# A change to a kernel

A Trainium2 kernel in raw Bass. Each change is traced through the code before it is run; then its result is given, and at the end why.

## The inputs

From the reference program:

~~~python
kernel_name = 'mk_gnn_ffn_d1_gnn_r8_a0ba56'
_drawn_inputs = setup_inputs
def setup_inputs(seed: int=0):
    np.random.seed(seed)
    _w = jnp.asarray
    def _rec_inputs():
        import jax
        import jax.numpy as jnp
        _gk = jax.random.key(seed)
        x = -6.415e-05 + 1 * jax.random.normal(jax.random.fold_in(_gk, 1), (1250, 512), jnp.float32)
        _s = jax.random.randint(jax.random.fold_in(_gk, 2), (10000,), 0, 1250, jnp.int32)
        _d = jax.random.randint(jax.random.fold_in(_gk, 3), (10000,), 0, 1250, jnp.int32)
        _loop = jnp.arange(1250, dtype=jnp.int32)
        src = jnp.concatenate([_s, _d, _loop])
        dst = jnp.concatenate([_d, _s, _loop])
        _o = jnp.argsort(dst, stable=True)
        src = src[_o]
        dst = dst[_o]
        edge_attr_512 = -8.16379e-05 + 0.999858 * jax.random.normal(jax.random.fold_in(_gk, 12), (21250, 512), jnp.float32)
        return (x, src, dst, edge_attr_512)
    x, src, dst, edge_attr_512 = _rec_inputs()
    def _L0_gnn_setup():
        import jax, jax.numpy as jnp
        import numpy as np
        N_NODES = 2500
        N_EDGES = 25000
        N_SEG = 16
        EXTENT = 32
        N_PATHS = 64
        OP_SIZE = N_SEG * EXTENT
        key = jax.random.key(seed)
        k1, k2, k3, k4, k5, k6 = jax.random.split(key, 6)
        x_nodes = jax.random.normal(k1, (N_NODES, OP_SIZE), dtype=jnp.float32)
        x_edges = jax.random.normal(k2, (N_EDGES, OP_SIZE), dtype=jnp.float32)
        path_coeffs = jax.random.normal(k3, (N_PATHS,), dtype=jnp.float32)
        src = jax.random.randint(k4, (N_EDGES,), 0, N_NODES, dtype=jnp.int64)
        dst = jax.random.randint(k5, (N_EDGES,), 0, N_NODES, dtype=jnp.int64)
        path_indices = jax.random.randint(k6, (N_PATHS, 3), 0, N_SEG, dtype=jnp.int64)
        return {'x_nodes': x_nodes, 'x_edges': x_edges, 'path_coeffs': path_coeffs, 'src': src, 'dst': dst, 'path_indices': path_indices}
    _L0_gnn_all = _L0_gnn_setup()
    _L0_gnn_in = {k: v for k, v in _L0_gnn_all.items() if k in ('path_coeffs', 'path_indices')}
    del _L0_gnn_all
    def _L0_ffn_setup():
        import jax, jax.numpy as jnp
        import numpy as np
        FP8_MAX = 448.0
        K, N = (512, 512)
        key = jax.random.key(seed)
        kx, kw = jax.random.split(key)
        x = jax.random.normal(kx, (8, 1024, K), dtype=jnp.float32)
        weight = jax.random.normal(kw, (K, N), dtype=jnp.float32) * 0.02
        return {'x': x, 'weight': weight}
    _L0_ffn_all = _L0_ffn_setup()
    _L0_ffn_in = {k: v for k, v in _L0_ffn_all.items() if k in ('weight',)}
    del _L0_ffn_all
    return {'x': x, 'src': src, 'dst': dst, 'edge_attr_512': edge_attr_512, 'L0_gnn_path_coeffs': _L0_gnn_in['path_coeffs'], 'L0_gnn_path_indices': _L0_gnn_in['path_indices'], 'L0_ffn_weight': _L0_ffn_in['weight']}
def setup_inputs(seed=0):
    import zlib
    import numpy as np
    out = dict(_drawn_inputs(seed))
    spreads = {}
    factors = {}
    for name, (base, spread) in spreads.items():
        noise = np.random.default_rng([zlib.crc32(name.encode()), seed]).standard_normal(out[name].shape)
        drawn = base * np.exp(spread * noise) if base else spread * noise
        out[name] = jnp.asarray(drawn.astype(out[name].dtype))
    for name, factor in factors.items():
        out[name] = (out[name] * factor).astype(out[name].dtype)
    return out
~~~

## The kernel

This version passes the check below. Parts that the changes do not touch are left out, as marked.

~~~python
import concourse.bass as bass
from concourse import mybir
from concourse.alu_op_type import AluOpType as ALU
from contextlib import ExitStack
NODES, EDGES, DIM, PATHS = 1250, 21250, 512, 64
SEGS, EXT = 16, 32
P = 128
QUARTERS, EIGHTH = 4, 8
QCOLS = SEGS * EIGHTH
WIN = 32
WIN_TILES, GROUP_TILES = 3, 12
GROUP_WINS = GROUP_TILES // WIN_TILES
FULL_TILES = EDGES // P
TAIL = EDGES - FULL_TILES * P
GROUPS = -(-(FULL_TILES + 1) // GROUP_TILES)
TILES = GROUPS * GROUP_TILES
WINS = TILES // WIN_TILES
PAIRS = GROUPS // 2
MAIN_TILES = 10
CHUNK = 16
CHUNKS = PATHS // CHUNK
BODY_CHUNKS = 2 * CHUNKS
AHEAD = 1
GEN_PASSES = -(-NODES // WIN)
# ... lines 25 to 30 stand in the diff
            ident_c, cols_c, elem_c, out):
    fp32, bf16, i32 = mybir.dt.float32, mybir.dt.bfloat16, mybir.dt.int32
    ACT = mybir.ActivationFunctionType
    AX = mybir.AxisListType.X
    ctx = ExitStack()
    with ctx:
        def sb(name, shape, dt=fp32):
            return ctx.enter_context(nc.sbuf_tensor(name, shape, dt))
        def pb(name, shape, dt=fp32):
            return ctx.enter_context(nc.psum_tensor(name, shape, dt))
        def sem(name):
            return ctx.enter_context(nc.semaphore(name))
        xn_dram = nc.dram_tensor("xn_dram", [NODES, DIM], fp32, kind="Internal").ap()
        table = nc.dram_tensor("sum_table", [QUARTERS, TABLE_ROWS, QCOLS], fp32, kind="Internal").ap()
        x1 = [sb(f"x1_{b}", [P, GROUP_TILES, DIM]) for b in range(2)]
        x2 = [sb(f"x2_{b}", [P, GROUP_TILES, DIM]) for b in range(2)]
        prod = [sb(f"prod_{s}", [P, GROUP_TILES, CHUNK, EXT]) for s in range(2)]
        onehot = [sb(f"onehot_{b}", [P, GROUP_TILES, WIN]) for b in range(2)]
        src_slot = [sb(f"src_slot_{b}", [P, GROUP_TILES], i32) for b in range(2)]
        sums = [sb(f"sums_{s}", [P, GROUP_WINS, CHUNK * EIGHTH]) for s in range(2)]
        sums_T = [sb(f"sums_T_{s}", [P, GROUP_WINS, P]) for s in range(2)]
        rows = [sb(f"rows_{b}", [P, GROUP_WINS, QCOLS]) for b in range(2)]
        src_sb = sb("src_sb", [P, TILES], i32)
        dst_sb = sb("dst_sb", [P, TILES], i32)
        dst_f = sb("dst_f", [P, TILES])
        rel_near = sb("rel_near", [P, TILES])
        rel_far = sb("rel_far", [P, TILES])
        outside = sb("outside", [P, TILES])
        above = sb("above", [P, TILES])
        outside_n = sb("outside_n", [P, 1])
        far_flag = sb("far_flag", [1, 1], i32)
        row_near = sb("row_near", [1, WINS], i32)
        row_far_f = sb("row_far_f", [1, WINS])
        row_far = sb("row_far", [1, WINS], i32)
        paths_sb = sb("paths_sb", [1, PATHS, 3], i32)
        off_a = sb("off_a", [1, PATHS])
        packed_f = sb("packed_f", [1, PATHS])
        packed = sb("packed", [1, PATHS], i32)
        i3_sb = sb("i3_sb", [P, CHUNKS], i32)
        coef_sb = sb("coef_sb", [P, CHUNKS])
        i3_col = sb("i3_col", [P, CHUNKS])
        combine = sb("combine", [P, CHUNKS, QCOLS])
        ident = sb("ident", [P, P])
        ident_b = sb("ident_b", [P, P], bf16)
        cols = sb("cols", [P, P])
        elem = sb("elem", [P, 2])
        ones = sb("ones", [P, P])
        zeros = sb("zeros", [P, QCOLS])
        stats = sb("stats", [P, NT, 6])
        mv = sb("mv", [P, NT, 2])
        var_e = sb("var_e", [P, NT])
        std = sb("std", [P, NT])
        inv = sb("inv", [P, NT])
        quot = sb("quot", [P, NT])
# ... lines 85 to 90 stand in the diff
        scale = sb("scale", [P, 2])
        scale_inv = sb("scale_inv", [P, 2])
        out_scale = sb("out_scale", [P, 1])
        nodes0 = prod[0][:, :, :, :].rearrange("p t q e -> p (t q e)")[:, 0:NT * DIM]\
            .rearrange("p (t c) -> p t c", c=DIM)
        normed0 = prod[1][:, :, :, :].rearrange("p t q e -> p (t q e)")[:, 0:NT * DIM]\
            .rearrange("p (t c) -> p t c", c=DIM)
# ... lines 98 to 104 stand in the diff
            .bitcast(bf16).rearrange("p (t k c) -> p t k c", k=4, c=P)
        res = normed0
        acc = [pb(f"acc_{s}", [P, GROUP_WINS, CHUNK * EIGHTH]) for s in range(2)]
# ... lines 108 to 118 stand in the diff
        s_var = sem("s_var")
        s_std = sem("s_std")
        s_normed = sem("s_normed")
        s_normed_out = sem("s_normed_out")
        s_dstf = sem("s_dstf")
# ... lines 124 to 129 stand in the diff
        s_zero = sem("s_zero")
        s_x1 = [sem(f"s_x1_{b}") for b in range(2)]
        s_x2 = [sem(f"s_x2_{b}") for b in range(2)]
        s_src = sem("s_src")
        s_onehot = [sem(f"s_onehot_{b}") for b in range(2)]
        s_prod = [sem(f"s_prod_{s}") for s in range(2)]
        s_scattered = [sem(f"s_scattered_{s}") for s in range(2)]
        s_sums = [sem(f"s_sums_{s}") for s in range(2)]
        s_turned = [sem(f"s_turned_{s}") for s in range(2)]
        s_sums_T = [sem(f"s_sums_T_{s}") for s in range(2)]
        s_combined = [sem(f"s_combined_{b}") for b in range(2)]
        s_rows = [sem(f"s_rows_{b}") for b in range(2)]
        s_added = [sem(f"s_added_{b}") for b in range(2)]
        s_rows_free = [sem(f"s_rows_free_{b}") for b in range(2)]
        s_far = sem("s_far")
# ... lines 145 to 158 stand in the diff
        s_mm = sem("s_mm")
        s_res = sem("s_res")
        s_out = sem("s_out")
        block = ctx.enter_context(nc.Block())
        def branch_on(eng, near, far):
            flag = eng.alloc_register("flag")
            eng.load(flag, far_flag[0:1, 0:1])
            with eng.If_eq(flag, 0):
                near()
            with eng.Else():
                with eng.Fori(0, GEN_PASSES) as p:
                    far(p)
# ... lines 171 to 184 stand in the diff
                             edges[bass.ds(row, MAIN_TILES * P), :].rearrange("(t p) c -> p t c", p=P))\
                    .then_inc(s_x2[b], 16)
                if not tail:
                    sp.dma_start(x2[b][:, MAIN_TILES:GROUP_TILES, :],
                                 edges[bass.ds(row + MAIN_TILES * P, 2 * P), :]
                                 .rearrange("(t p) c -> p t c", p=P)).then_inc(s_x2[b], 16)
                else:
                    sp.dma_start(x2[b][:, MAIN_TILES:GROUP_TILES, :],
                                 edges[EDGES - P:EDGES, :].rearrange("(o p) c -> p o c", o=1)
# ... lines 194 to 201 stand in the diff
                        load(2 * it + b, b)
                with sp.Fori(1, PAIRS - 1) as it:
                    step(it)
# ... lines 205 to 220 stand in the diff
                sp.dma_start(out[t * P:t * P + n, :], res[0:n, t, :]).then_inc(s_out, 16)
            sp.wait_ge(s_out, 16 * NT)
        @block.gpsimd
        def _(pool):
            def take_wait():
                pool.sem_inc(s_waited_pool, 1)
            def indices(g, b):
                nc.gpsimd.tensor_copy(src_slot[b][:, :], src_sb[:, bass.ds(g * GROUP_TILES, GROUP_TILES)])\
                    .then_inc(s_src, 1)
            def gather(n, it, b):
                pool.wait_ge(s_src, (n * PAIRS + it) * 2 + (b + 1))
                take_wait()
                for t in range(GROUP_TILES):
                    nc.gpsimd.indirect_dma_start(
                        out=x1[b][:, t, :], out_offset=None, in_=xn_dram,
                        in_offset=bass.IndirectOffsetOnAxis(ap=src_slot[b][:, t:t + 1], axis=0))\
                        .then_inc(s_x1[b], 16)
# ... lines 238 to 243 stand in the diff
                    pool.dma_start(table[:, bass.ds(row, WIN), :], rows[b][:, w, :], accum_op=ALU.add)\
                        .then_inc(s_added[b], 16)
                    pool.wait_ge(s_added[b], k * (16 * GROUP_WINS) + 16 * (w + 1))
                    if w < GROUP_WINS - 1:
                        take_wait()
                pool.sem_inc(s_rows_free[b], 1)
            def edge_pass(n, row_of, regs):
                for b in range(2):
                    indices(b, b)
                    gather(n, 0, b)
                with pool.Fori(1, PAIRS) as it:
                    for b in range(2):
                        k = n * PAIRS + it
                        pool.wait_ge(s_prod[1], AHEAD + k * CHUNKS + (2 * b - 2))
                        take_wait()
                        indices(2 * it + b, b)
                        gather(n, it, b)
                        add_rows(n, it - 1, b, row_of, regs)
                for b in range(2):
                    add_rows(n, PAIRS - 1, b, row_of, regs)
            for b in range(2):
                pool.sem_inc(s_rows_free[b], AHEAD)
            nc.gpsimd.memset(zeros[:, :], 0.0).then_inc(s_zero, 1)
# ... lines 267 to 282 stand in the diff
                    .then_inc(s_far, 1)
                pool.wait_ge(s_far, p * 3 + 4)
                take_wait()
                nc.gpsimd.tensor_copy(row_far[:, :], row_far_f[:, :]).then_inc(s_far, 1)
                pool.wait_ge(s_far, p * 3 + 5)
            branch_on(pool, near, far)
            pool.nop().then_inc(s_table_done, 1)
        @block.vector
        def _(dve):
            chain = [0]
            def link(ins):
# ... lines 294 to 358 stand in the diff
            link(nc.vector.tensor_scalar(i3_col[:, :], i3_sb[:, :], float(EIGHTH), elem[:, 0:1], ALU.mult, ALU.add))
            for c in range(CHUNKS):
# ... lines 361 to 368 stand in the diff
                                    apply_absolute_value=True).then_inc(s_wmax, 1)
            dve.wait_ge(s_mxT, 1)
# ... lines 371 to 378 stand in the diff
                nc.vector.tensor_tensor(
                    onehot[b][:, :, :],
                    rel[:, bass.ds(g * GROUP_TILES, GROUP_TILES)].rearrange("p (t o) -> p t o", o=1)
                    .broadcast_to((P, GROUP_TILES, WIN)),
                    cols[:, 0:WIN].rearrange("p (o n) -> p o n", o=1).broadcast_to((P, GROUP_TILES, WIN)),
                    ALU.is_equal).then_inc(s_onehot[b], 1)
            def load_paths(c):
                for h in range(2):
                    dve.load(regs[16 * h:16 * h + 16], packed[0:1, c * CHUNK + 16 * h:c * CHUNK + 16 * h + 16])
            def edge_pass(n, rel):
                with dve.Fori(0, PAIRS) as it:
                    k = n * PAIRS + it
                    for b in range(2):
                        load_paths(0)
                        dve.wait_ge(s_x1[b], k * (16 * GROUP_TILES) + 16 * GROUP_TILES)
                        dve.wait_ge(s_x2[b], k * 32 + 32)
                        for c in range(CHUNKS):
                            s = c % 2
                            dve.wait_ge(s_scattered[s], AHEAD + k * CHUNKS + (2 * b + c // 2))
                            if c == 0:
                                windows(rel, 2 * it + b, b)
                            for q in range(CHUNK):
                                r = regs[(c % 2) * CHUNK + q]
                                dve.reg_alu(ra, r, 0xFFFF, ALU.bitwise_and)
                                dve.reg_alu(rb, r, 16, ALU.logical_shift_right)
                                a = dve.snap(ra, min_val=0, max_val=DIM - EXT)
                                bb = dve.snap(rb, min_val=0, max_val=DIM - EXT)
                                last = nc.vector.tensor_tensor(prod[s][:, :, q, :], x1[b][:, :, bass.ds(a, EXT)],
                                                               x2[b][:, :, bass.ds(bb, EXT)], ALU.mult)
                            last.then_inc(s_prod[s], 1)
                            if c == 1:
                                load_paths(2)
            def far(p):
                dve.wait_ge(s_far, p * 3 + 2)
                dve.sem_inc(s_waited_dve, 1)
# ... lines 414 to 460 stand in the diff
                with act.Fori(0, PAIRS) as it:
                    k = n * PAIRS + it
                    for c in range(BODY_CHUNKS + 1):
                        s = c % 2
                        if c >= 1:
                            act.wait_ge(s_turned[1 - s], k * CHUNKS + ((c - 1) // 2 + 1))
                            nc.scalar.activation(sums_T[1 - s][:, :, :], turn[1 - s][:, :, :], ACT.Copy)\
                                .then_inc(s_sums_T[1 - s], 1)
                        if c < BODY_CHUNKS:
                            act.wait_ge(s_scattered[s], AHEAD + k * CHUNKS + (c // 2 + 1))
                            nc.scalar.activation(sums[s][:, :, :], acc[s][:, :, :], ACT.Copy).then_inc(s_sums[s], 1)
                        if c in (CHUNKS, 2 * CHUNKS):
                            b = c // CHUNKS - 1
                            act.wait_ge(s_combined[b], k + 1)
# ... lines 475 to 485 stand in the diff
                pe.sem_inc(s_scattered[s], AHEAD)
            pe.wait_ge(s_dstf, 1)
            nc.tensor.matmul(small[:, 0:WINS], ones[0:1, :], dst_f[0:1, 0:TILES:WIN_TILES], start=True, stop=True)\
                .then_inc(s_base, 1)
            pe.wait_ge(s_outside, 1)
            nc.tensor.matmul(small[0:1, 64:65], outside_n[:, :], ones[:, 0:1], start=True, stop=True)\
                .then_inc(s_outside_sum, 1)
            pe.wait_ge(s_const, 16 * 3)
            def spread_max(k, n):
                pe.wait_ge(s_wmax, n)
                nc.tensor.transpose(small[0:1, 128:256], mx[:, k:k + 1], ident[:, :]).then_inc(s_mxT, 1)
# ... lines 497 to 505 stand in the diff
                    pe.wait_ge(s_onehot[b], k + 1)
                pe.wait_ge(s_prod[s], AHEAD + k * CHUNKS + (2 * b + c // 2 + 1))
                pe.wait_ge(s_sums[s], AHEAD + k * CHUNKS + (2 * b + c // 2))
                for t in range(GROUP_TILES):
                    for q in range(QUARTERS):
                        last = nc.tensor.matmul(acc[s][32 * q:32 * q + 32, t // WIN_TILES, :], onehot[b][:, t, :],
                                                prod[s][:, t, :, EIGHTH * q:EIGHTH * q + EIGHTH],
                                                start=(t == 0), stop=(t == GROUP_TILES - 1),
                                                skip_group_check=True)
                last.then_inc(s_scattered[s], 1)
            def turn_chunk(k, c):
                s = c % 2
                pe.wait_ge(s_sums[s], AHEAD + k * CHUNKS + (c // 2 + 1))
                pe.wait_ge(s_sums_T[s], AHEAD + k * CHUNKS + c // 2)
                for w in range(GROUP_WINS):
                    last = nc.tensor.transpose(turn[s][:, w, :], sums[s][:, w, :], ident[:, :])
                last.then_inc(s_turned[s], 1)
            def combine_chunk(k, c):
                s, b, cc = c % 2, c // CHUNKS, c % CHUNKS
                pe.wait_ge(s_sums_T[s], AHEAD + k * CHUNKS + (c // 2 + 1))
                if cc == 0:
                    pe.wait_ge(s_rows[b], AHEAD + k)
                for w in range(GROUP_WINS):
                    last = nc.tensor.matmul(comb[b][:, w, :], sums_T[s][:, w, :], combine[:, cc, :],
                                            start=(cc == 0 and w == 0), stop=(cc == CHUNKS - 1),
                                            skip_group_check=True)
                if cc == CHUNKS - 1:
                    last.then_inc(s_combined[b], 1)
            def edge_pass(n):
                with pe.Fori(0, PAIRS) as it:
                    k = n * PAIRS + it
                    for c in range(BODY_CHUNKS + 1):
                        if c >= 1:
                            turn_chunk(k, c - 1)
                        if c < BODY_CHUNKS:
                            scatter(k, c // CHUNKS, c % CHUNKS)
                        if c >= 1:
# ... lines 543 to 564 stand in the diff
    from concourse.bass_utils import run_bass_kernel_spmd
    x, src, dst, edges, coef, paths, weight = (np.asarray(a) for a in (
        x, src, dst, edge_attr_512, L0_gnn_path_coeffs, L0_gnn_path_indices, L0_ffn_weight))
    order = np.concatenate([np.arange(FULL_TILES * P)] + [np.arange(EDGES - P, EDGES)] * 2)
    elem = np.stack([np.arange(P) % EIGHTH, np.where(np.arange(P) < P - TAIL, -1e5, 0.0)], 1)
    arrays = {
        "x": x,
        "x_quarters": x.reshape(NODES, SEGS, QUARTERS, EIGHTH).transpose(2, 0, 1, 3).reshape(QUARTERS, NODES, QCOLS),
        "edges": edges,
        "src_t": src[order].reshape(TILES, P).T,
        "dst_t": dst[order].reshape(TILES, P).T,
        "paths": paths,
        "i3_rep": np.repeat(paths[:, 2].reshape(CHUNKS, CHUNK), EIGHTH, 1).T,
        "coef_rep": np.repeat(coef.reshape(CHUNKS, CHUNK), EIGHTH, 1).T,
        "weight_q": weight.reshape(SEGS, QUARTERS, EIGHTH, SEGS, QUARTERS, EIGHTH).transpose(1, 0, 2, 4, 3, 5)
        .reshape(QUARTERS, P, DIM),
# ... lines 581 to 588 left out
    out = nc.dram_tensor("out", (NODES, DIM), mybir.dt.float32, kind="ExternalOutput").ap()
    gnn_ffn(nc, **aps, out=out)
    r = run_bass_kernel_spmd(nc, [arrays], core_ids=[0])
    return np.ascontiguousarray(r.results[0]["out"].reshape(NODES, QUARTERS, SEGS, EIGHTH).transpose(0, 2, 1, 3)
                                .reshape(NODES, DIM))
~~~

## The check

Each version is built for the chip and then run in the instruction-level simulator with its race detector on. The run must end, and the outputs must be finite and agree with the reference within bounds. A version can fail by a data race, a semaphore race, a deadlock, NaN or inf, wrong values, a read of memory that it has not written, or a refusal by the build. The simulator fills memory that was never written with NaN and refuses most reads of bytes that still belong to an earlier tile.

## Change 1, to the kernel above

~~~diff
--- before.py
+++ after.py
@@ -25,6 +25,9 @@
 TABLE_ROWS = NODES + WIN
 NT = 10
 LAST = NODES - (NT - 1) * P
+HALF = NT // 2
+PAIR = 2
+NPAIRS = NT // PAIR
 FP8_MAX = 448.0
 F32_ROUND = 1.5 * 2.0 ** 20
 def gnn_ffn(nc, x, x_quarters, edges, src_t, dst_t, paths, i3_rep, coef_rep, weight_q,
@@ -85,6 +88,8 @@
         rstd = sb("rstd", [P, NT])
         wq = sb("wq", [P, QUARTERS, DIM], bf16)
         mx = sb("mx", [P, 2])
+        mx_tile = sb("mx_tile", [P, NT])
+        shift = sb("shift", [P, NT])
         mx_all = sb("mx_all", [1, 2])
         mx_bc = sb("mx_bc", [P, 2])
         mx_inv = sb("mx_inv", [P, 2])
@@ -98,7 +103,7 @@
         w_sb, w_tmp, w_exp = (sb(name, [P, QUARTERS, DIM])[:, :, :] for name in ("w_sb", "w_tmp", "w_exp"))
         nodes1 = x1[0][:, 0:NT, :]
         y = x2[0][:, 0:NT, :]
-        tmp = x2[1][:, 0:NT, :]
+        expo = x2[1][:, 0:NT, :]
         yq = prod[0][:, :, :, :].rearrange("p t q e -> p (t q e)")[:, 0:NT * DIM // 2]\
             .bitcast(bf16).rearrange("p (t c) -> p t c", c=DIM)
         yqT = prod[0][:, :, :, :].rearrange("p t q e -> p (t q e)")[:, NT * DIM // 2:NT * DIM]\
@@ -108,11 +113,14 @@
         turn = [pb(f"turn_{s}", [P, GROUP_WINS, P]) for s in range(2)]
         comb = [pb(f"comb_{b}", [P, GROUP_WINS, QCOLS]) for b in range(2)]
         small = pb("small", [P, 512])
-        turn_b = [turn[s][:, :, :].rearrange("p w c -> p (w c)")[:, 0:2 * P].bitcast(bf16)
-                  .rearrange("p (q c) -> p q c", q=QUARTERS) for s in range(2)]
+        turn_b = [turn[s][:, :, :].rearrange("p w c -> p (w c)").bitcast(bf16)
+                  .rearrange("p (t q c) -> p t q c", t=PAIR, q=QUARTERS) for s in range(2)]
+        ffn_out = [t[:, :, :].rearrange("p a b -> p (a b)") for t in (*comb, *acc)]
         s_const = sem("s_const")
-        s_nodes = sem("s_nodes")
-        s_idx = sem("s_idx")
+        s_nodes = [sem(f"s_nodes_{h}") for h in range(2)]
+        s_dst = sem("s_dst")
+        s_src_in = sem("s_src_in")
+        s_paths = sem("s_paths")
         s_weight = sem("s_weight")
         s_init = sem("s_init")
         s_dve = sem("s_dve")
@@ -124,6 +132,7 @@
         s_base = sem("s_base")
         s_outside = sem("s_outside")
         s_outside_sum = sem("s_outside_sum")
+        s_flag = sem("s_flag")
         s_ready = sem("s_ready")
         s_combine = sem("s_combine")
         s_table_init = sem("s_table_init")
@@ -145,14 +154,18 @@
         s_waited_pool = sem("s_waited_pool")
         s_waited_dve = sem("s_waited_dve")
         s_table_done = sem("s_table_done")
-        s_pass = sem("s_pass")
-        s_back = sem("s_back")
+        s_back = [sem(f"s_back_{h}") for h in range(2)]
         s_zrow = sem("s_zrow")
         s_wmax = sem("s_wmax")
         s_mxT = sem("s_mxT")
         s_mx1 = sem("s_mx1")
         s_mxb = sem("s_mxb")
-        s_idb = sem("s_idb")
+        s_norm = sem("s_norm")
+        s_y = sem("s_y")
+        s_xscale = sem("s_xscale")
+        s_v = sem("s_v")
+        s_expo = sem("s_expo")
+        s_magic = sem("s_magic")
         s_yq = sem("s_yq")
         s_yT = sem("s_yT")
         s_yTc = sem("s_yTc")
@@ -171,14 +184,12 @@
             eng.nop()
         @block.sync
         def _(sp):
-            sp.dma_start(nodes0[:, 0:NT - 1, :],
-                         x[0:(NT - 1) * P, :].rearrange("(t p) c -> p t c", p=P)).then_inc(s_nodes, 16)
+            sp.dma_start(nodes0[:, 0:HALF, :],
+                         x[0:HALF * P, :].rearrange("(t p) c -> p t c", p=P)).then_inc(s_nodes[0], 16)
+            sp.dma_start(nodes0[:, HALF:NT - 1, :],
+                         x[HALF * P:(NT - 1) * P, :].rearrange("(t p) c -> p t c", p=P)).then_inc(s_nodes[1], 16)
             sp.wait_ge(s_zrow, 1)
-            sp.dma_start(nodes0[0:LAST, NT - 1, :], x[(NT - 1) * P:NODES, :]).then_inc(s_nodes, 16)
-            sp.dma_start(table[:, 0:NODES, :], x_quarters).then_inc(s_table_init, 16)
-            sp.wait_ge(s_zero, 1)
-            for q in range(QUARTERS):
-                sp.dma_start(table[q, NODES:TABLE_ROWS, :], zeros[0:WIN, :]).then_inc(s_table_init, 16)
+            sp.dma_start(nodes0[0:LAST, NT - 1, :], x[(NT - 1) * P:NODES, :]).then_inc(s_nodes[1], 16)
             def load(g, b, tail=False):
                 row = g * (GROUP_TILES * P)
                 sp.dma_start(x2[b][:, 0:MAIN_TILES, :],
@@ -194,8 +205,9 @@
                                  .broadcast_to((P, 2, DIM))).then_inc(s_x2[b], 16)
             def edge_pass(n):
                 sp.wait_ge(s_prod[1], n * (PAIRS * CHUNKS) + AHEAD)
-                for b in range(2):
-                    load(b, b)
+                load(0, 0)
+                sp.wait_ge(s_normed_out, 16 * 3)
+                load(1, 1)
                 def step(it):
                     for b in range(2):
                         sp.wait_ge(s_prod[1], AHEAD + (n * PAIRS + it) * CHUNKS + (2 * b - 2))
@@ -205,16 +217,16 @@
                 for b in range(2):
                     sp.wait_ge(s_prod[1], AHEAD + (n * PAIRS + PAIRS - 1) * CHUNKS + (2 * b - 2))
                     load(GROUPS - 2 + b, b, tail=(b == 1))
-            sp.wait_ge(s_ready, 1)
+            sp.wait_ge(s_flag, 1)
             branch_on(sp, lambda: edge_pass(0), edge_pass)
             sp.wait_ge(s_table_done, 1)
-            for q in range(QUARTERS):
-                sp.dma_start(nodes1[:, 0:NT - 1, q * QCOLS:(q + 1) * QCOLS],
-                             table[q, 0:(NT - 1) * P, :].rearrange("(t p) c -> p t c", p=P)).then_inc(s_back, 16)
-            sp.wait_ge(s_zrow, 2)
-            for q in range(QUARTERS):
-                sp.dma_start(nodes1[0:LAST, NT - 1, q * QCOLS:(q + 1) * QCOLS],
-                             table[q, (NT - 1) * P:NODES, :]).then_inc(s_back, 16)
+            for t in range(NT):
+                n = P if t < NT - 1 else LAST
+                if t == NT - 1:
+                    sp.wait_ge(s_zrow, 2)
+                sp.dma_start(nodes1[0:n, t, :].rearrange("p (q c) -> p q c", q=QUARTERS),
+                             table[:, t * P:t * P + n, :].rearrange("q p c -> p q c"))\
+                    .then_inc(s_back[t // HALF], 16)
             for t in range(NT):
                 sp.wait_ge(s_res, t + 1)
                 n = P if t < NT - 1 else LAST
@@ -238,6 +250,7 @@
             def add_rows(n, it, b, row_of, regs):
                 pool.load(regs, row_of[0:1, bass.ds((2 * it + b) * GROUP_WINS, GROUP_WINS)])
                 k = n * PAIRS + it
+                pool.wait_ge(s_table_init, 16 * (1 + QUARTERS))
                 pool.wait_ge(s_rows[b], AHEAD + k + 1)
                 for w in range(GROUP_WINS):
                     row = pool.snap(regs[w], min_val=0, max_val=TABLE_ROWS - WIN)
@@ -267,16 +280,15 @@
             nc.gpsimd.memset(row_far_f[:, :], 0.0).then_inc(s_far, 1)
             pool.wait_ge(s_far, 1)
             nc.gpsimd.tensor_copy(row_far[:, :], row_far_f[:, :]).then_inc(s_far, 1)
-            pool.wait_ge(s_idx, 16 * 2)
-            pool.wait_ge(s_const, 16 * 3)
-            pool.wait_ge(s_ready, 1)
+            pool.wait_ge(s_src_in, 16)
+            pool.wait_ge(s_flag, 1)
             pool.wait_ge(s_far, 2)
-            pool.wait_ge(s_normed_out, 16 * 2)
-            pool.wait_ge(s_table_init, 16 * (1 + QUARTERS))
+            pool.wait_ge(s_normed_out, 16 * 3)
             regs = [pool.alloc_register(f"row_{w}") for w in range(GROUP_WINS)]
             def near():
                 edge_pass(0, row_near, regs)
             def far(p):
+                pool.wait_ge(s_ready, 1)
                 edge_pass(p, row_far, regs)
                 nc.gpsimd.tensor_scalar(rel_far[:, :], rel_far[:, :], float(-WIN), None, ALU.add).then_inc(s_far, 1)
                 nc.gpsimd.tensor_scalar(row_far_f[:, :], row_far_f[:, :], float(WIN), None, ALU.add)\
@@ -294,65 +306,72 @@
                 chain[0] += 1
                 ins.then_inc(s_dve, 1)
                 dve.wait_ge(s_dve, chain[0])
-            def layer_stats(nodes, t):
-                link(nc.vector.bn_stats(stats[:, t, :], nodes[:, t, :]))
-                nc.vector.bn_aggr(mv[:, t, :], stats[:, t, :]).then_inc(s_dve, 1)
-                chain[0] += 1
-            def rstd_of(k):
+            def layer_stats(nodes, h):
+                tiles = range(h * HALF, (h + 1) * HALF)
+                first = chain[0]
+                for t in tiles:
+                    chain[0] += 1
+                    nc.vector.bn_stats(stats[:, t, :], nodes[:, t, :]).then_inc(s_dve, 1)
+                for i, t in enumerate(tiles):
+                    dve.wait_ge(s_dve, first + i + 1)
+                    chain[0] += 1
+                    nc.vector.bn_aggr(mv[:, t, :], stats[:, t, :]).then_inc(s_dve, 1)
                 dve.wait_ge(s_dve, chain[0])
-                nc.vector.tensor_scalar(var_e[:, :], mv[:, :, 1], 1e-5, None, ALU.add).then_inc(s_var, 1)
+                nc.vector.tensor_scalar(var_e[:, h * HALF:(h + 1) * HALF], mv[:, h * HALF:(h + 1) * HALF, 1],
+                                        1e-5, None, ALU.add).then_inc(s_var, 1)
+            def rstd_of(h, k):
+                cs = slice(h * HALF, (h + 1) * HALF)
                 dve.wait_ge(s_std, k)
-                link(nc.vector.reciprocal(inv[:, :], std[:, :]))
-                link(nc.vector.tensor_tensor(quot[:, :], var_e[:, :], inv[:, :], ALU.mult))
-                link(nc.vector.tensor_tensor(quot[:, :], quot[:, :], std[:, :], ALU.add))
-                link(nc.vector.tensor_scalar(quot[:, :], quot[:, :], 0.5, None, ALU.mult))
-                link(nc.vector.reciprocal(rstd[:, :], quot[:, :]))
+                link(nc.vector.reciprocal(inv[:, cs], std[:, cs]))
+                link(nc.vector.tensor_tensor(quot[:, cs], var_e[:, cs], inv[:, cs], ALU.mult))
+                link(nc.vector.tensor_tensor(quot[:, cs], quot[:, cs], std[:, cs], ALU.add))
+                link(nc.vector.tensor_scalar(quot[:, cs], quot[:, cs], 0.5, None, ALU.mult))
+                link(nc.vector.reciprocal(rstd[:, cs], quot[:, cs]))
             def fp8_scale(k):
                 link(nc.vector.tensor_scalar(mx_bc[:, k:k + 1], small[:, k:k + 1], 1e-12, None, ALU.max))
                 link(nc.vector.reciprocal(mx_inv[:, k:k + 1], mx_bc[:, k:k + 1]))
                 link(nc.vector.tensor_scalar(scale[:, k:k + 1], mx_inv[:, k:k + 1], FP8_MAX, None, ALU.mult))
                 link(nc.vector.reciprocal(scale_inv[:, k:k + 1], scale[:, k:k + 1]))
-            def to_fp8(src, t1, t2, dst, k):
-                link(nc.vector.tensor_scalar(t1, src, scale[:, k:k + 1], FP8_MAX, ALU.mult, ALU.min))
-                link(nc.vector.tensor_scalar(t1, t1, -FP8_MAX, None, ALU.max))
-                link(nc.vector.tensor_scalar(t2.bitcast(i32), t1.bitcast(i32), 0x7F800000, None, ALU.bitwise_and))
-                link(nc.vector.tensor_scalar(t2, t2, 2.0 ** -6, F32_ROUND, ALU.max, ALU.mult))
-                link(nc.vector.tensor_tensor(t1, t1, t2, ALU.add))
-                return nc.vector.tensor_tensor(dst, t1, t2, ALU.subtract)
-            for s in range(2):
-                dve.sem_inc(s_prod[s], AHEAD)
+            def weight_to_fp8():
+                link(nc.vector.tensor_scalar(w_tmp, w_sb, scale[:, 1:2], FP8_MAX, ALU.mult, ALU.min))
+                link(nc.vector.tensor_scalar(w_tmp, w_tmp, -FP8_MAX, None, ALU.max))
+                link(nc.vector.tensor_scalar(w_exp.bitcast(i32), w_tmp.bitcast(i32), 0x7F800000, None,
+                                             ALU.bitwise_and))
+                link(nc.vector.tensor_scalar(w_exp, w_exp, 2.0 ** -6, F32_ROUND, ALU.max, ALU.mult))
+                link(nc.vector.tensor_tensor(w_tmp, w_tmp, w_exp, ALU.add))
+                nc.vector.tensor_tensor(wq[:, :, :], w_tmp, w_exp, ALU.subtract).then_inc(s_wmax, 1)
             nc.vector.memset(nodes0[96:P, NT - 1, :], 0.0).then_inc(s_zrow, 1)
             link(nc.vector.memset(ones[:, :], 1.0))
-            dve.wait_ge(s_idx, 16 * 2)
+            dve.wait_ge(s_dst, 16)
             nc.vector.tensor_copy(dst_f[:, :], dst_sb[:, :]).then_inc(s_dstf, 1)
-            dve.wait_ge(s_nodes, 32)
-            for t in range(NT):
-                layer_stats(nodes0, t)
-            rstd_of(1)
-            for t in range(NT):
-                last = nc.vector.tensor_scalar(normed0[:, t, :], nodes0[:, t, :], mv[:, t, 0:1], rstd[:, t:t + 1],
-                                               ALU.subtract, ALU.mult)
-            last.then_inc(s_normed, 1)
-            dve.wait_ge(s_const, 16 * 3)
             dve.wait_ge(s_base, 1)
             link(nc.vector.tensor_tensor(rel_near[:, :].rearrange("p (w t) -> p w t", t=WIN_TILES),
                                          dst_f[:, :].rearrange("p (w t) -> p w t", t=WIN_TILES),
                                          small[:, 0:WINS].rearrange("p (w o) -> p w o", o=1)
                                          .broadcast_to((P, WINS, WIN_TILES)), ALU.subtract))
-            link(nc.vector.tensor_copy(row_near[:, :], small[0:1, 0:WINS]))
-            link(nc.vector.tensor_scalar(outside[:, :], rel_near[:, :], 0.0, None, ALU.is_lt))
+            nc.vector.tensor_copy(row_near[:, :], small[0:1, 0:WINS])
+            nc.vector.tensor_scalar(outside[:, :], rel_near[:, :], 0.0, None, ALU.is_lt)
             link(nc.vector.tensor_scalar(above[:, :], rel_near[:, :], float(WIN - 1), None, ALU.is_gt))
             link(nc.vector.tensor_tensor(outside[:, :], outside[:, :], above[:, :], ALU.add))
             nc.vector.reduce_sum(outside_n[:, :], outside[:, :], AX).then_inc(s_outside, 1)
-            dve.wait_ge(s_outside, 1)
+            dve.wait_ge(s_outside_sum, 1)
+            nc.vector.tensor_copy(far_flag[:, :], small[0:1, 64:65]).then_inc(s_flag, 1)
+            for h in range(2):
+                dve.wait_ge(s_nodes[h], 16 * (h + 1))
+                layer_stats(nodes0, h)
+                rstd_of(h, h + 1)
+                for t in range(h * HALF, (h + 1) * HALF):
+                    last = nc.vector.tensor_scalar(normed0[:, t, :], nodes0[:, t, :], mv[:, t, 0:1],
+                                                   rstd[:, t:t + 1], ALU.subtract, ALU.mult)
+                last.then_inc(s_normed, 1)
+            dve.wait_ge(s_const, 16 * 3)
+            link(nc.vector.tensor_copy(rel_far[:, :], dst_f[:, :]))
             for rel in (rel_near, rel_far):
-                if rel is rel_far:
-                    link(nc.vector.tensor_copy(rel_far[:, :], dst_f[:, :]))
-                link(nc.vector.memset(rel[0:P, FULL_TILES + 1:TILES], -1e5))
+                nc.vector.memset(rel[:, FULL_TILES + 1:TILES], -1e5)
                 link(nc.vector.tensor_tensor(rel[:, FULL_TILES:FULL_TILES + 1], rel[:, FULL_TILES:FULL_TILES + 1],
                                              elem[:, 1:2], ALU.add))
-            dve.wait_ge(s_idx, 16 * 5)
-            link(nc.vector.tensor_scalar(off_a[:, :], paths_sb[:, :, 0], float(EXT), None, ALU.mult))
+            dve.wait_ge(s_paths, 16 * 3)
+            nc.vector.tensor_scalar(off_a[:, :], paths_sb[:, :, 0], float(EXT), None, ALU.mult)
             link(nc.vector.tensor_scalar(packed_f[:, :], paths_sb[:, :, 1], float(EXT * 65536), None, ALU.mult))
             link(nc.vector.tensor_tensor(packed_f[:, :], packed_f[:, :], off_a[:, :], ALU.add))
             link(nc.vector.tensor_copy(packed[:, :], packed_f[:, :]))
@@ -361,8 +380,6 @@
                 last = nc.vector.tensor_scalar(combine[:, c, :], cols[:, :], i3_col[:, c:c + 1], coef_sb[:, c:c + 1],
                                                ALU.is_equal, ALU.mult)
             last.then_inc(s_combine, 1)
-            dve.wait_ge(s_outside_sum, 1)
-            link(nc.vector.tensor_copy(far_flag[:, :], small[0:1, 64:65]))
             nc.vector.tensor_copy(ident_b[:, :], ident[:, :]).then_inc(s_ready, 1)
             dve.wait_ge(s_weight, 16)
             nc.vector.tensor_reduce(mx[:, 1:2], w_sb.rearrange("p a b -> p (a b)"), AX, ALU.max,
@@ -371,8 +388,7 @@
             nc.vector.reduce_max(mx_all[:, 1:2], small[0:1, 128:256], AX).then_inc(s_mx1, 1)
             dve.wait_ge(s_mxb, 1)
             fp8_scale(1)
-            link(to_fp8(w_sb, w_tmp, w_exp, wq[:, :, :], 1))
-            nc.vector.engine_nop().then_inc(s_wmax, 1)
+            weight_to_fp8()
             regs = [dve.alloc_register(f"path_{p}") for p in range(PATHS // 2)]
             ra, rb = dve.alloc_register("off_a"), dve.alloc_register("off_b")
             def windows(rel, g, b):
@@ -414,47 +430,84 @@
                 edge_pass(p, rel_far)
             branch_on(dve, lambda: edge_pass(0, rel_near), far)
             nc.vector.memset(nodes1[96:P, NT - 1, :], 0.0).then_inc(s_zrow, 1)
-            dve.wait_ge(s_back, 16 * 2 * QUARTERS)
+            for h in range(2):
+                dve.wait_ge(s_back[h], 16 * HALF)
+                layer_stats(nodes1, h)
+            for h in range(2):
+                rstd_of(h, 3 + h)
+                cs = slice(h * HALF, (h + 1) * HALF)
+                nc.vector.scalar_tensor_tensor(out=shift[:, cs], in0=mv[:, cs, 0], scalar=-1.0, in1=rstd[:, cs],
+                                               op0=ALU.mult, op1=ALU.mult).then_inc(s_norm, 1)
             for t in range(NT):
-                layer_stats(nodes1, t)
-            rstd_of(2)
-            for t in range(NT):
-                link(nc.vector.tensor_scalar(y[:, t, :], nodes1[:, t, :], mv[:, t, 0:1], rstd[:, t:t + 1],
-                                             ALU.subtract, ALU.mult))
-            nc.vector.tensor_reduce(mx[:, 0:1], y.rearrange("p a b -> p (a b)"), AX, ALU.max,
-                                    apply_absolute_value=True).then_inc(s_wmax, 1)
+                dve.wait_ge(s_y, t + 1)
+                nc.vector.tensor_reduce(mx_tile[:, t:t + 1], y[:, t, :], AX, ALU.max,
+                                        apply_absolute_value=True).then_inc(s_dve, 1)
+                chain[0] += 1
+            dve.wait_ge(s_dve, chain[0])
+            nc.vector.reduce_max(mx[:, 0:1], mx_tile[:, :], AX).then_inc(s_wmax, 1)
             dve.wait_ge(s_mxT, 2)
             nc.vector.reduce_max(mx_all[:, 0:1], small[0:1, 128:256], AX).then_inc(s_mx1, 1)
             dve.wait_ge(s_mxb, 2)
             fp8_scale(0)
-            link(nc.vector.tensor_tensor(out_scale[:, :], scale_inv[:, 0:1], scale_inv[:, 1:2], ALU.mult))
-            for t in range(NT):
-                to_fp8(y[:, t, :], y[:, t, :], tmp[:, t, :], yq[:, t, :], 0).then_inc(s_yq, 1)
-            for t in range(NT):
-                dve.wait_ge(s_mm, t + 1)
-                nc.vector.scalar_tensor_tensor(
-                    out=res[:, t, :], in0=comb[t % 2][:, :, :].rearrange("p a b -> p (a b)"),
-                    scalar=out_scale[:, 0:1], in1=nodes1[:, t, :],
-                    op0=ALU.mult, op1=ALU.add).then_inc(s_res, 1)
+            nc.vector.scalar_tensor_tensor(out=out_scale[:, :], in0=scale_inv[:, 0:1], scalar=-1.0,
+                                           in1=scale_inv[:, 1:2], op0=ALU.mult, op1=ALU.mult).then_inc(s_xscale, 1)
+            def clip(i):
+                ts = slice(PAIR * i, PAIR * i + PAIR)
+                dve.wait_ge(s_v, i + 1)
+                link(nc.vector.tensor_scalar(y[:, ts, :], y[:, ts, :], FP8_MAX, -FP8_MAX, ALU.min, ALU.max))
+                nc.vector.tensor_scalar(expo[:, ts, :].bitcast(i32), y[:, ts, :].bitcast(i32), 0x7F800000, None,
+                                        ALU.bitwise_and).then_inc(s_expo, 1)
+            def round_pair(i):
+                ts = slice(PAIR * i, PAIR * i + PAIR)
+                dve.wait_ge(s_magic, i + 1)
+                link(nc.vector.scalar_tensor_tensor(out=y[:, ts, :], in0=expo[:, ts, :], scalar=F32_ROUND * 2.0 ** -6,
+                                                    in1=y[:, ts, :], op0=ALU.max, op1=ALU.add))
+                nc.vector.scalar_tensor_tensor(out=yq[:, ts, :], in0=expo[:, ts, :], scalar=F32_ROUND * 2.0 ** -6,
+                                               in1=y[:, ts, :], op0=ALU.max, op1=ALU.subtract).then_inc(s_yq, 1)
+            def results(i):
+                for t in range(PAIR * i, PAIR * i + PAIR):
+                    dve.wait_ge(s_mm, t + 1)
+                    nc.vector.scalar_tensor_tensor(out=res[:, t, :], in0=ffn_out[t % 4], scalar=out_scale[:, 0:1],
+                                                   in1=nodes1[:, t, :], op0=ALU.mult, op1=ALU.add).then_inc(s_res, 1)
+            clip(0)
+            for i in range(NPAIRS):
+                if i + 1 < NPAIRS:
+                    clip(i + 1)
+                round_pair(i)
+                if i >= 2:
+                    results(i - 2)
+            for i in range(NPAIRS - 2, NPAIRS):
+                results(i)
         @block.scalar
         def _(act):
-            act.dma_start(src_sb[:, :], src_t).then_inc(s_idx, 16)
-            act.dma_start(dst_sb[:, :], dst_t).then_inc(s_idx, 16)
+            act.dma_start(dst_sb[:, :], dst_t).then_inc(s_dst, 16)
+            act.dma_start(src_sb[:, :], src_t).then_inc(s_src_in, 16)
             act.dma_start(ident[:, :], ident_c).then_inc(s_const, 16)
             act.dma_start(cols[:, :], cols_c).then_inc(s_const, 16)
             act.dma_start(elem[:, :], elem_c).then_inc(s_const, 16)
-            act.wait_ge(s_idx, 32)
-            act.dma_start(paths_sb[:, :, :], paths.rearrange("(o p) k -> o p k", o=1)).then_inc(s_idx, 16)
-            act.dma_start(i3_sb[:, :], i3_rep).then_inc(s_idx, 16)
-            act.dma_start(coef_sb[:, :], coef_rep).then_inc(s_idx, 16)
+            act.dma_start(paths_sb[:, :, :], paths.rearrange("(o p) k -> o p k", o=1)).then_inc(s_paths, 16)
+            act.dma_start(i3_sb[:, :], i3_rep).then_inc(s_paths, 16)
+            act.dma_start(coef_sb[:, :], coef_rep).then_inc(s_paths, 16)
+            def roots(k):
+                act.wait_ge(s_var, k)
+                cs = slice((k - 1) % 2 * HALF, ((k - 1) % 2 + 1) * HALF)
+                nc.scalar.activation(std[:, cs], var_e[:, cs], ACT.Sqrt).then_inc(s_std, 1)
+            roots(1)
+            act.wait_ge(s_normed, 1)
+            act.dma_start(xn_dram[0:HALF * P, :].rearrange("(t p) c -> p t c", p=P),
+                          normed0[:, 0:HALF, :]).then_inc(s_normed_out, 16)
             act.dma_start(w_sb, weight_q.rearrange("q k n -> k q n")).then_inc(s_weight, 16)
-            act.wait_ge(s_var, 1)
-            nc.scalar.activation(std[:, :], var_e[:, :], ACT.Sqrt).then_inc(s_std, 1)
-            act.wait_ge(s_normed, 1)
-            act.dma_start(xn_dram[0:(NT - 1) * P, :].rearrange("(t p) c -> p t c", p=P),
-                          normed0[:, 0:NT - 1, :]).then_inc(s_normed_out, 16)
+            roots(2)
+            act.wait_ge(s_normed, 2)
+            act.dma_start(xn_dram[HALF * P:(NT - 1) * P, :].rearrange("(t p) c -> p t c", p=P),
+                          normed0[:, HALF:NT - 1, :]).then_inc(s_normed_out, 16)
             act.dma_start(xn_dram[(NT - 1) * P:NODES, :], normed0[0:LAST, NT - 1, :]).then_inc(s_normed_out, 16)
-            act.wait_ge(s_ready, 1)
+            act.wait_ge(s_zero, 1)
+            act.wait_ge(s_x1[0], 16 * GROUP_TILES)
+            for q in range(QUARTERS):
+                act.dma_start(table[q, NODES:TABLE_ROWS, :], zeros[0:WIN, :]).then_inc(s_table_init, 16)
+            act.dma_start(table[:, 0:NODES, :], x_quarters).then_inc(s_table_init, 16)
+            act.wait_ge(s_flag, 1)
             for ahead in (*s_sums, *s_sums_T, *s_rows):
                 act.sem_inc(ahead, AHEAD)
             def edge_pass(n):
@@ -475,11 +528,32 @@
                             act.wait_ge(s_rows_free[b], AHEAD + k)
                             nc.scalar.activation(rows[b][:, :, :], comb[b][:, :, :], ACT.Copy).then_inc(s_rows[b], 1)
             branch_on(act, lambda: edge_pass(0), edge_pass)
-            act.wait_ge(s_var, 2)
-            nc.scalar.activation(std[:, :], var_e[:, :], ACT.Sqrt).then_inc(s_std, 1)
+            roots(3)
+            roots(4)
             for t in range(NT):
-                act.wait_ge(s_yT, t + 1)
-                nc.scalar.activation(yqT[:, t, :, :], turn_b[t % 2], ACT.Copy).then_inc(s_yTc, 1)
+                act.wait_ge(s_norm, t // HALF + 1)
+                nc.scalar.activation(y[:, t, :], nodes1[:, t, :], ACT.Identity, bias=shift[:, t:t + 1],
+                                     scale=rstd[:, t:t + 1]).then_inc(s_y, 1)
+            def scaled(i):
+                ts = slice(PAIR * i, PAIR * i + PAIR)
+                nc.scalar.activation(y[:, ts, :], y[:, ts, :], ACT.Copy, scale=scale[:, 0:1]).then_inc(s_v, 1)
+            def magic(i):
+                ts = slice(PAIR * i, PAIR * i + PAIR)
+                act.wait_ge(s_expo, i + 1)
+                nc.scalar.activation(expo[:, ts, :], expo[:, ts, :], ACT.Copy, scale=F32_ROUND).then_inc(s_magic, 1)
+            def turned(i):
+                act.wait_ge(s_yT, i + 1)
+                nc.scalar.activation(yqT[:, PAIR * i:PAIR * i + PAIR, :, :], turn_b[i % 2], ACT.Copy).then_inc(s_yTc, 1)
+            act.wait_ge(s_xscale, 1)
+            scaled(0)
+            scaled(1)
+            for i in range(NPAIRS):
+                magic(i)
+                if i + 2 < NPAIRS:
+                    scaled(i + 2)
+                if i >= 1:
+                    turned(i - 1)
+            turned(NPAIRS - 1)
         @block.tensor
         def _(pe):
             for s in range(2):
@@ -497,9 +571,10 @@
                 pe.wait_ge(s_mx1, 2 - k)
                 nc.tensor.matmul(small[:, k:k + 1], ones[0:1, :], mx_all[0:1, k:k + 1], start=True, stop=True)\
                     .then_inc(s_mxb, 1)
-            pe.wait_ge(s_ready, 1)
+            pe.wait_ge(s_flag, 1)
             spread_max(1, 1)
             pe.wait_ge(s_combine, 1)
+            pe.wait_ge(s_ready, 1)
             def scatter(k, b, c):
                 s = c % 2
                 if c == 0:
@@ -543,22 +618,25 @@
                             combine_chunk(k, c - 1)
             branch_on(pe, lambda: edge_pass(0), edge_pass)
             spread_max(0, 3)
-            for t in range(NT + 1):
-                if t < NT:
-                    pe.wait_ge(s_yq, t + 1)
-                    if t >= 2:
-                        pe.wait_ge(s_yTc, t - 1)
-                    for q in range(QUARTERS):
-                        last = nc.tensor.transpose(turn_b[t % 2][:, q, :], yq[:, t, q * P:(q + 1) * P], ident_b[:, :])
+            for i in range(NPAIRS + 1):
+                if i < NPAIRS:
+                    pe.wait_ge(s_yq, i + 1)
+                    if i >= 2:
+                        pe.wait_ge(s_yTc, i - 1)
+                    for h in range(PAIR):
+                        for q in range(QUARTERS):
+                            last = nc.tensor.transpose(turn_b[i % 2][:, h, q, :],
+                                                       yq[:, PAIR * i + h, q * P:(q + 1) * P], ident_b[:, :])
                     last.then_inc(s_yT, 1)
-                if t >= 1:
-                    pe.wait_ge(s_yTc, t)
-                    if t >= 3:
-                        pe.wait_ge(s_res, t - 2)
-                    for q in range(QUARTERS):
-                        last = nc.tensor.matmul(comb[(t - 1) % 2][:, :, :], yqT[:, t - 1, q, :], wq[:, q, :],
-                                                start=(q == 0), stop=(q == QUARTERS - 1))
-                    last.then_inc(s_mm, 1)
+                if i >= 1:
+                    pe.wait_ge(s_yTc, i)
+                    for t in range(PAIR * (i - 1), PAIR * i):
+                        if t >= 4:
+                            pe.wait_ge(s_res, t - 3)
+                        for q in range(QUARTERS):
+                            last = nc.tensor.matmul(ffn_out[t % 4], yqT[:, t, q, :], wq[:, q, :],
+                                                    start=(q == 0), stop=(q == QUARTERS - 1))
+                        last.then_inc(s_mm, 1)
 def kernel(x, src, dst, edge_attr_512, L0_gnn_path_coeffs, L0_gnn_path_indices, L0_ffn_weight):
     import numpy as np
     import concourse.bacc as bacc
~~~

### Trace

1. Hunks in order.
 - Constants: `HALF=5`, `PAIR=2`, `NPAIRS=5`.
 - SBUF: `mx_tile` and `shift`, each [128,10]. `tmp` becomes `expo` over `x2[1]`.
 - PSUM views: `turn_b` covers the whole of `turn[s]`; `ffn_out` is comb[0], comb[1], acc[0], acc[1].
 - Semaphores: `s_nodes` split in two, `s_idx` split into `s_dst`, `s_src_in`, `s_paths`; new `s_flag`, `s_norm`, `s_y`, `s_xscale`, `s_v`, `s_expo`, `s_magic`; `s_back` split in two.
 - Sync: node loads in halves, table initialisation removed, `load(1, 1)` behind `s_normed_out`, read-back per tile.
 - Pool: the `s_table_init` wait moves into `add_rows`; `s_ready` gives way to `s_flag`.
 - Vector: stats per half, index work first, the FFN in pairs; the opening loop over `s_prod` removed.
 - Scalar: loads reordered, xn stores in halves, table initialisation added, FFN scaling added.
 - Tensor: `s_flag` wait, transposes and matmuls by pairs.

2. Node loads. `s_nodes[0]` receives one DMA, 16; `s_nodes[1]` receives two, 32. The waits are `16 * (h + 1)`, so 16 and 32. Each is the full total of its semaphore, so no partial count can satisfy it. The tail load follows `s_zrow` 1, set by the memset of partitions 96 to 127. Closes.

3. Split index loads. `dst_sb` is awaited at `s_dst` 16 before the copy to `dst_f`; `src_sb` at `s_src_in` 16 on pool before `indices`; paths, i3 and coef at `s_paths` 48. All are full totals. `ident`, `cols` and `elem` are covered by `s_const` 48 on vector and tensor.

4. Does the flag exist before the branches? `far_flag` is copied from `small[0:1, 64:65]` after `s_outside_sum`, then `s_flag` becomes 1. Tensor computes that column from `outside_n` after `s_outside` 1, and `outside_n` depends only on `dst_f` and `small[:, 0:WINS]`. Nothing in this chain needs the sync load or a gather, so `s_flag` reaches 1 and every `branch_on` can be entered.

5. Normalised nodes. `roots(1)` waits `s_var` 1, writes std columns 0:5, and `s_std` becomes 1; `rstd_of(0, 1)` waits 1. For h=1, `roots(2)` waits `s_var` 2 and `rstd_of(1, 2)` waits 2. Between them scalar waits `s_normed` 1, which vector gives without needing `roots(2)`. The three stores bring `s_normed_out` to 48, the value waited on by pool and by sync. No cycle here.

6. Table initialisation moves to scalar after `s_x1[0]` reaches 16*12=192. Pool issues the group-0 gathers after `s_flag`, `s_far` 2 and 48 on `s_normed_out`; neither it nor scalar's earlier work needs the table. Five DMAs give 80, equal to `16 * (1 + QUARTERS)`. `add_rows` waits for it before accumulating. Closes.

7. The removed vector loop. Before the change vector opened with `for s in range(2):` and `dve.sem_inc(s_prod[s], AHEAD)`. The diff deletes both lines. Who else raises `s_prod`? The remaining seeds are `pool.sem_inc(s_rows_free[b], AHEAD)`, `pe.sem_inc(s_scattered[s], AHEAD)`, and scalar's `for ahead in (*s_sums, *s_sums_T, *s_rows)`. None names `s_prod`. No added line holds such an increment, and the one left-out stretch is in the host function. The only increment left is `last.then_inc(s_prod[s], 1)` in vector's `edge_pass`.

8. Waits on `s_prod`, with `AHEAD = 1`. Sync at n=0: `sp.wait_ge(s_prod[1], n * (PAIRS * CHUNKS) + AHEAD)`, hence `s_prod[1] >= 1`, and this stands ahead of `load(0, 0)`. Formerly the seed satisfied it at once. Could vector's first products meet it instead? In trip it=0, b=0 vector runs `load_paths(0)`, then waits `s_x1[0] >= 192`, then `s_x2[0] >= 32`. `s_x2[0]` is raised only by `load`, issued only by sync. Sync has issued no `load` yet, because it stands at `s_prod[1] >= 1`. The first increment of `s_prod[1]` comes at c=1 of this very trip, past the `s_x2[0]` wait. So sync waits for vector's product and vector waits for sync's edge rows.

9. Does the other branch or another engine break the cycle? With the far branch, p=0 gives the same wait and the same vector body. Tensor's `scatter` at c=0 waits `s_prod[0] >= AHEAD + 0 + 1 = 2`, where vector would supply only 1 for its first chunk, so tensor is off by one as well. Pool finishes its two opening gathers and then waits `s_prod[1] >= 1 + CHUNKS - 2`, from k=1 with b=0, which is 3. Scalar waits on `s_scattered` above the seed: 2 for c=0, supplied only by tensor. All five engines end blocked, and no DMA in flight can raise `s_prod`.

10. Can an earlier failure precede the hang?
 - `turn_b`: 512 fp32 words bitcast to 1024 bf16 is 2 x 4 x 128, one 2 KiB bank. The Trainium skill's PSUM page says a transpose of 2-byte elements writes two slots as one word, right at unit step and even aligned runs; runs of 128 meet that.
 - `scalar_tensor_tensor` on `ffn_out` has one PSUM tensor input, and `nodes1` is in SBUF. The [P,1] scalars start at partition 0.
 - `nc.scalar.activation` with pointer scale and bias: the ScalarE page allows both as per-partition operands.
 - Added SBUF is 80 bytes per partition. No refusal shows.

11. Data races ahead of the cycle. `row_near` and `outside` are now written unlinked, but the link after `above` holds the reader of `outside`, and the Trainium skill states that the VectorE queue is strict FIFO, so the later completion follows theirs. The two memsets of `rel` touch columns `FULL_TILES + 1` onward, disjoint from the following column update. `xn_dram` is gathered only after 48. `normed0` and `nodes0` share `prod`, whose first overwrite lies behind the blocked waits. Nothing fails before the hang.

12. FFN part, briefly: `s_v`, `s_expo`, `s_magic`, `s_yq`, `s_yT`, `s_yTc` each rise by one per pair, and `s_mm`, `s_res` by one per tile, with 4 output banks and `t - 3` as reuse wait. It is never reached.

13. Weighing: the missing `s_prod` seed produces a cycle between sync and vector in the first trip, on every schedule and in either branch. The other places close. The forecast is that the run stops with sync at `s_prod[1] >= 1` and vector at `s_x2[0] >= 32`.

Verdict before the run: it deadlocks (chance of passing: 3 in 100).

### Result

The version deadlocked.

~~~text
DeadlockException: Deadlock detected!
simulate(): machine quiescent with 6 timeline(s) still parked — deadlock:
  Core 0: DVE waits for SP, SP waits for DVE.
  The program has branches, so an instruction said to be still to come may never run.
  Core 0: DVE is stuck at I-6801 (FusedRegOps, just before kernel.py:395): s_x2_0 (Sem124) is 0 and must be >= 32. SP I-61 (DMACopy, kernel.py:195) would add 16, but SP is stuck at it; 11 more instructions would add to it.
  Core 0: SP is stuck at I-61 (DMACopy, kernel.py:195): s_prod_1 (Sem130) is 0 and must be >= 1. DVE I-1703 (TensorTensor, kernel.py:422) would add 1, but comes 98 instructions after I-6801, where DVE is stuck; 7 more instructions would add to it.
  Core 0: PL is stuck at I-342 (EventSemaphore, just before kernel.py:240): s_prod_1 (Sem130) is 0 and must be >= 3. DVE I-1703 (TensorTensor, kernel.py:422) would add 1, but comes 98 instructions after I-6801, where DVE is stuck; 7 more instructions would add to it.
  Core 0: ACT is stuck at I-5388 (Activation, kernel.py:524): s_scattered_0 (Sem131) is 1 and must be >= 2. PE I-5642 (Matmult, kernel.py:586) would add 1, but comes 49 instructions after I-7069, where PE is stuck; 7 more instructions would add to it.
  Core 0: PE is stuck at I-7069 (FusedRegOps, just before kernel.py:586): s_onehot_0 (Sem127) is 0 and must be >= 1. DVE I-1222 (TensorTensor, kernel.py:395) would add 1, but comes 2 instructions after I-6801, where DVE is stuck; 1 more instruction would add to it.
~~~

## Trying a fix

Steps 7 and 8 name this fault: the deleted `s_prod` seed. SP I-61 finds `s_prod_1` 0 where 1 is needed; DVE I-6801 finds `s_x2_0` 0 where 32 is needed. As step 9 counts, both semaphores need the seed, so the repair restores it on vector.

~~~diff
--- before.py
+++ after.py
@@ -341,4 +341,6 @@
                 link(nc.vector.tensor_tensor(w_tmp, w_tmp, w_exp, ALU.add))
                 nc.vector.tensor_tensor(wq[:, :, :], w_tmp, w_exp, ALU.subtract).then_inc(s_wmax, 1)
+            for s in range(2):
+                dve.sem_inc(s_prod[s], AHEAD)
             nc.vector.memset(nodes0[96:P, NT - 1, :], 0.0).then_inc(s_zrow, 1)
             link(nc.vector.memset(ones[:, :], 1.0))
~~~

Sync can then pass `s_prod[1] >= 1` and issue `load(0, 0)`, and the waits of 2 in `scatter` and 3 on pool match the products again. The early seed exposes no live data: `x2` has no earlier user, and the gathers still wait for `s_normed_out` 48. The main risk is the paired FFN, which the hang hid; its counts and its four output banks close on recount, and both sign flips cancel. Chance of passing: 90 in 100.

The patched version passed the check.

The pass confirms that the missing seed was the whole fault the check could see and that the paired FFN behind it holds in the simulator; the patched version was not run on a chip. The patch cures the fault: it supplies the count that the waits assume. It gives up no overlap and no other part of the change. A seed placed later in vector's program, before its `branch_on`, would break the cycle too.

## Why change 1 failed

The rule comes from the code: a wait never ends if its only increment lies behind another engine's wait that only the first engine's later work can satisfy. The kernel before the change had the same waits and was protected by the seed.

A chip would hang as well: these are plain semaphore waits, and the Trainium skill's page on debugging hangs lists an unsatisfiable set of waits among the usual causes. No run on a chip is shown here.

The trace in hindsight. The forecast was right. Step 7 decided it by searching for any other increment of `s_prod`; step 8 closed the cycle. Step 9 names tensor's wait of 2 on `s_prod[0]`, which is correctly computed, while the message shows PE parked slightly earlier, on `s_onehot_0`. The patched version passed the check, which settles for the simulator, in the branch that the run took, the doubts closed in steps 2 to 6 and 10 to 12: the split semaphores, the moved table initialisation, the unlinked vector writes and the paired FFN. The run showed no second fault.

To carry over. When a change rewrites part of an engine's program, list every semaphore increment that was deleted and recompute the waits that count on it, from the first trip on, such as those written with an `AHEAD` offset.
